# Attention with top-2 expert routing, feed-forward and two layer norms

A Trainium2 kernel in raw Bass, and a series of changes to it. Each change is traced through the code, then its result is given.

Five engine programs are generated over one list of ticks, and each engine issues its own share of every tick in program order; ticks order nothing between engines, only semaphores do. For each of eight batches attention and routing come first, then gpsimd scatters its token rows into the DRAM buffers `xs`, where 46 tiles of 256 rows are run through the experts. For each tile sync reads an expert number and a row from `tab`, loads rows into `XT` and weights from `ws` into one of five `W` slots; tensor, scalar and vector pass each tile through as two units, using three PSUM banks by turns. At the end gpsimd gathers the expert outputs into `yc`, and vector and scalar combine and normalize them in `F[b % 4]`. Counted waits on semaphores such as `s_h`, `s_relu`, `s_n0` and `s_cent` order every hand-over.

## The inputs

The reference program's inputs, by name, type and shape:

~~~text
L0_attn_x: float32 [8, 512, 128]
L0_attn_w_qkv: float32 [128, 384]
L0_attn_w_out: float32 [128, 128]
L0_attn_b_out: float32 [128]
L0_attn_mask_logits: float32 [5]
L0_ffn_Wr: float32 [8, 128]
L0_ffn_br: float32 [8]
L0_ffn_W1: float32 [8, 512, 128]
L0_ffn_b1: float32 [8, 512]
L0_ffn_W2: float32 [8, 128, 512]
L0_ffn_b2: float32 [8, 128]
L0_ffn_gamma: float32 [128]
L0_ffn_beta: float32 [128]
~~~

## The kernel

This version passes the check below. Parts that the changes do not touch are left out, as marked.

~~~python
from contextlib import ExitStack
import numpy as np
import concourse.bass as bass
from concourse import mybir
from concourse.alu_op_type import AluOpType as ALU
ACT = mybir.ActivationFunctionType
F32 = mybir.dt.float32
F32R = mybir.dt.float32r
BF16 = mybir.dt.bfloat16
I32 = mybir.dt.int32
U32 = mybir.dt.uint32
X = mybir.AxisListType.X
NB = 8
SCALE = 1.0 / np.sqrt(8.0)
EPS = 1e-5
MAGIC = 0x5F3759DF
HS = 32
STEPS = HS * NB
LAG = 15
T_XIN, T_Q, T_K, T_FIRST, T_HALF, T_V, T_MX = -40, -36, -34, -25, 4, 13, 11
T_PV = LAG + 3
T_OE = T_PV + 7
T_OL, T_REC, T_RB, T_XB = T_OE + 26, T_OE + 30, T_OE + 32, T_OE + 33
T_NORM, T_OUT, T_LN, T_NEWT = 60, 64, 66, 68
T_X1, T_ROUTE, T_GAP, T_W, T_ONE = 71, 73, 74, 76, 76
T_RANK, T_SEND = 78, 80
T_TABLE, T_BETA = T_RANK + 3, T_SEND + 10
T_FILL, SPARE_AT = 10, (121, 153)
GROUPS = ((0, 6), (6, 8))
TR, RP = 256, 2
TILES = [(2 * 512 * (hi - lo) + 8 * (TR - 1)) // TR for lo, hi in GROUPS]
SPARE = [n - 2 * 512 * (hi - lo) // TR for n, (lo, hi) in zip(TILES, GROUPS)]
REGION = [512 * (hi - lo) for lo, hi in GROUPS]
ALL_TILES = sum(TILES)
UNITS = 2 * ALL_TILES
GROUP_OF = [0] * 6 + [1] * 2
T_B = STEPS + 2
D_Y = 3
Y_FREE = -(-(STEPS + T_PV + 1 - T_B - D_Y) // 2)
T_XT, T_LOAD, T_YE, T_ZT = -3, -9, 2 + D_Y, 3 + D_Y
C_AT = [T_B + 2 * (TILES[0] - 1) + T_ZT + 4 + 5 * k for k in range(6)]
C_AT += [max(C_AT[5] + 17, T_B + 2 * (ALL_TILES - 1) + T_ZT + 2) + 3 * k for k in range(2)]
C_STAGES = ("load", "sum", "sd0", "rs0", "norm0", "gam", "res", "sd1", "rs1", "norm1", "store")
C_APART = [dict(zip(C_STAGES, at)) for at in ((0, 8, 9, 10, 11, 14, 16, 17, 18, 19, 21),
                                              (0, 1, 1, None, None, None, 2, 3, 3, 4, 5))]
G_END = C_AT[7] + 6
XB, WB, ZB = 4, 5, 3
class Once:
    def __init__(self, engine):
        self.engine, self.passed = engine, {}
    def wait_ge(self, sem, n):
        if n > self.passed.get(id(sem), 0):
            self.engine.wait_ge(sem, n)
            self.passed[id(sem)] = n
def batch_at(G, offset):
    b, rest = divmod(G - offset, HS)
    return b if rest == 0 and 0 <= b < NB else None
def group_at(G, offset):
    n, rest = divmod(G - offset, 8)
    return n if rest == 0 and 0 <= n < 4 * NB else None
def tile_at(G, offset):
    i, rest = divmod(G - T_B - offset, 2)
    return i if rest == 0 and 0 <= i < ALL_TILES else None
def step_at(G, offset):
    u = G - offset
    return u if 0 <= u < STEPS else None
TICKS = range(T_XIN, G_END)
def ring_order():
    uses = []
    for G in TICKS:
        u = step_at(G, LAG)
        if u is not None:
            uses += [("t", 2 * u), ("t", 2 * u + 1)]
        for name, at in (("q", T_Q), ("k", T_K), ("v", T_V)):
            if batch_at(G, at) is not None:
                uses.append((name, batch_at(G, at)))
        if group_at(G, T_MX) is not None:
            uses.append(("mx", group_at(G, T_MX)))
        for half in range(2):
            if batch_at(G, T_OUT + half) is not None:
                uses.append(("out", 2 * batch_at(G, T_OUT + half) + half))
        if batch_at(G, T_RANK) is not None:
            uses.append(("rank", batch_at(G, T_RANK)))
        if tile_at(G, T_XT) is not None:
            uses.append(("x", tile_at(G, T_XT)))
        if tile_at(G, T_ZT) is not None:
            uses.append(("z", tile_at(G, T_ZT)))
    return uses
def final_at(G, stage):
    return [b for b in range(NB) if C_APART[b // 6][stage] is not None and G == C_AT[b] + C_APART[b // 6][stage]]
USES = ring_order()
PLACE = {use: n for n, use in enumerate(USES)}
def build_program(nc, x, xT, wqkvT, wv, w_outT, b_out, mlog, wrT, br, w1T, w2T, biasT, gamma, beta,
                  basis, center, ident_c, tri_c, base_c, table_c, betaT, out):
    with ExitStack() as ctx:
        def sb(name, shape, dt=F32):
            return ctx.enter_context(nc.sbuf_tensor(name, shape, dt))
        def psum(name, shape):
            return ctx.enter_context(nc.psum_tensor(name, shape, F32))
        def sem(name):
            return ctx.enter_context(nc.semaphore(name))
        def sems(name, n):
            return [sem(f"{name}{i}") for i in range(n)]
        def dram(name, shape, dt=F32):
            return nc.dram_tensor(name, shape, dt, kind="Internal").ap()
# ... lines 106 to 136 left out
        CW = sb("CW", [128, 136])
# ... lines 138 to 149 left out
        TC = sb("TC", [128, 12 + 64 + 31 + 8])
        fill = sb("fill", [128, 512])
        QK = [sb(f"QK{i}", [128, 4, 2, 512], F32R) for i in range(2)]
        P = sb("P", [128, 12, 512])
        X1 = sb("X1", [128, 8, 4, 128])
        bias = sb("bias", [128, 8, 5])
        W = [sb(f"W{i}", [128, 2053], F32R) for i in range(WB)]
        BT = [w[:, 2048:2053].bitcast(F32) for w in W]
        rw = sb("rw", [128, 2, 1024])
        Vp = [sb(f"V{i}", [128, 1040]) for i in range(2)]
        V = [v[:, 0:1024].rearrange("p (t h d) -> p t h d", t=4, h=16) for v in Vp]
        xTs = [sb(f"xTs{i}", [128, 512]) for i in range(4)]
        xTb = sb("xTb", [128, 512])
# ... lines 163 to 165 left out
        M = [sb(f"M{i}", [128, 4, 128], F32R) for i in range(2)]
        QT = [sb(f"QT{i}", [128, 512], F32R) for i in range(3)]
# ... lines 168 to 171 left out
        R = [sb(f"R{i}", [128, 4, 136]) for i in range(2)]
# ... lines 173 to 187 left out
        XT = [sb(f"XT{i}", [128, RP, 128]) for i in range(XB)]
# ... lines 189 to 202 left out
        F = [pf[:, 3072 + 512 * i:3072 + 512 * i + 512].rearrange("p (t d) -> p t d", t=4) for i in range(4)]
        bs = Oe[:].rearrange("p a b -> p (a b)")
        wqk_t, cm = Oc[:, 0:256], Oc[:, 256:384]
        qk_dram = [dram(f"qk_dram{i}", (3, 128, 2, 512)) for i in range(2)]
        o_dram = [dram(f"o_dram{i}", (16, 32, 512)) for i in range(2)]
        r_dram = [dram(f"r_dram{i}", (16, 512)) for i in range(2)]
        ws = dram("ws", (8, 128, 2064))
        xs = [dram(f"xs{i}", (8 * REGION[i] + TR * SPARE[i], 128)) for i in range(2)]
        out_v = out.rearrange("b (t p) d -> b p t d", p=128)
        thr, lower, iota, iota8 = TC[:, 0:12], TC[:, 12:76], TC[:, 76:107], TC[:, 107:115]
        def rows(ap_row, n=128):
            return ap_row.partition_broadcast(n)
        def over(ap):
            return ap.unsqueeze(2).to_broadcast([128, 4, 8])
        def over_t(ap, n, t=4):
            return ap.unsqueeze(1).to_broadcast([128, t, n])
        freed_by = {"t": s_exp, "q": s_qc, "k": s_qc, "v": s_vs, "mx": s_qt, "out": s_r, "rank": s_base,
                    "x": s_xl, "z": s_z}
        def freed(use):
            name, n = use
            if name in "qk" and n == 0:
                return s_q0lo, 1 + (name == "k")
            count = {"q": 2 * n - 1, "k": 2 * n, "rank": n + 2}.get(name, n + 1)
            return freed_by[name], count
        def bank(name, n):
            return psT[PLACE[name, n] % 3]
        def head_v(b, kt, h):
            return Vp[b % 2][:, 256 * kt + 16 * h:256 * kt + 16 * h + 32]
        def h_bank(n):
            return (psS[0][:, 0, :], psS[0][:, 1, :], psS[1][:, 0, :])[n % 3]
        def y_bank(i):
            return psO[:, 0:TR] if i >= Y_FREE and (i - Y_FREE) % 2 == 0 else psS[1][:, 1, 0:TR]
        def sync_program():
# ... lines 236 to 251 left out
            sp.dma_start(brs[:], rows(br)).then_inc(d_rest, 16)
            sp.dma_start(bT[:], betaT).then_inc(d_rest, 16)
            sp.dma_start(base0[:].rearrange("p g e -> p (g e)"), rows(base_c)).then_inc(d_rest, 16)
            sp.dma_start(TC[:], rows(table_c)).then_inc(d_rest, 16)
            sp.dma_start(ga[:], rows(gamma)).then_inc(d_rest, 16)
            sp.dma_start(be[:], rows(beta)).then_inc(d_rest, 16)
            row, expert = [None] * ALL_TILES, None
            for G in TICKS:
                b = batch_at(G, T_XIN)
                if b is not None and b >= 2:
                    if b >= 4:
                        o.wait_ge(s_xtb, b - 3)
                    sp.dma_start(xTs[b % 4][:], xT[:, 512 * b:512 * b + 512]).then_inc(d_x[b % 4], 16)
# ... lines 265 to 294 left out
                if (G - 14) % 16 == 0 and 0 <= e < 8:
                    o.wait_ge(s_wlo, 2 * e + 2)
                    sp.dma_start(ws[e][:, 0:2048], W[e % WB][:, 0:2048].bitcast(F32)).then_inc(d_ws, 16)
                    if e < 6:
                        sp.dma_start(rw[:, e % 2, 0:512], w1T[:, 512 * e + 1024:512 * e + 1536]
# ... lines 300 to 304 left out
                if G == 58:
                    o.wait_ge(s_b2, 1)
                    sp.dma_start(ws[:, :, 2048:2053].rearrange("e p c -> p e c"), bias[:]).then_inc(d_bias, 16)
                if G in SPARE_AT:
                    i = SPARE_AT.index(G)
# ... lines 310 to 349 left out
                if i is not None:
# ... lines 351 to 357 left out
                        o.wait_ge(d_fill, 32)
                        for b in range(lo, hi):
                            o.wait_ge(d_fb[b % 4], 16 * (b // 4 + 1))
                    if i == 0:
                        o.wait_ge(d_ws, 128)
                        o.wait_ge(d_bias, 32)
                    expert = sp.value_load(tab[k][0:1, 0, n:n + 1], min_val=0, max_val=7)
                    row[i] = sp.value_load(tab[k][0:1, 1, n:n + 1], min_val=0, max_val=8 * REGION[k] + TR * SPARE[k] - TR)
                    if i >= XB:
                        o.wait_ge(p_x, i - XB + 1)
                    sp.dma_start(XT[i % XB][:].rearrange("p r c -> p (r c)"),
                                 xs[k][bass.ds(row[i], TR), :].rearrange("(p r) c -> p (r c)", r=RP)
                                 ).then_inc(d_xb[i % XB], 16)
                    if i >= WB:
                        o.wait_ge(s_y, 2 * (i - WB) + 2)
                        o.wait_ge(s_ye, i - WB + 1)
                    sp.dma_start(W[i % WB][:].bitcast(F32),
                                 ws[bass.ds(expert, 1), :, 0:2053].rearrange("o p c -> p (o c)")).then_inc(d_w[i % WB], 16)
                i = tile_at(G, T_ZT + 1)
                if i is not None:
                    k = 0 if i < TILES[0] else 1
                    o.wait_ge(s_z, i + 1)
                    sp.dma_start(xs[k][bass.ds(row[i], TR), :].rearrange("(p r) c -> p (r c)", r=RP),
                                 zt[i % ZB][:].rearrange("p r c -> p (r c)")).then_inc(d_yd[i % ZB], 16)
# ... lines 382 to 384 left out
            for i in range(4):
                o.wait_ge(d_fin[i], 16 * NB // 4)
        def tensor_program():
            o = Once(pe)
            def take(name, n):
                v = PLACE[name, n]
                if v >= 3:
                    o.wait_ge(*freed(USES[v - 3]))
                return psT[v % 3]
            o.wait_ge(s_zero, 1)
            pe.matmul(psO[:], On[:, 0:128], On[:], start=True, stop=True).then_inc(s_fold, 1)
            o.wait_ge(s_cm, 5)
            o.wait_ge(d_first, 48)
            pe.matmul(psS[0][:, 0, 0:128], wqk_t[:, 0:128], cm, start=True, stop=True)
            pe.matmul(psS[0][:, 0, 128:256], wqk_t[:, 128:256], cm, start=True, stop=True).then_inc(s_fold, 1)
            for G in TICKS:
                if G == T_K + 1:
                    o.wait_ge(d_out_w, 64)
                    pe.matmul(psS[0][:, 1, 0:8], CW[:, 0:128], wrs[:], start=True, stop=True).then_inc(s_fold, 1)
                    o.wait_ge(s_set, 3)
                    pe.matmul(psS[1][:, 0, 0:136], woT[:], CW[:], start=True, stop=True).then_inc(s_fold, 1)
                    o.wait_ge(s_set, 4)
                u, v = step_at(G, 0), step_at(G, LAG)
                if v is not None:
# ... lines 409 to 413 left out
                    r = slice(64 * vp, 64 * vp + 32)
                    pe.matmul(take("t", 2 * v)[:], vk[r], vq[r], start=True, stop=True).then_inc(s_t, 1)
                if u is not None:
                    b, m = divmod(u, HS)
# ... lines 418 to 422 left out
                    for j in (2 * p, 2 * p + 1):
                        r = slice(32 * j, 32 * j + 32)
                        pe.matmul(psS[u % 2][:, j % 2, :], q[r], k[r], start=True, stop=True).then_inc(s_s, 1)
                if v is not None:
                    r = slice(64 * vp + 32, 64 * vp + 64)
                    pe.matmul(take("t", 2 * v + 1)[:], vk[r], vq[r], start=True, stop=True).then_inc(s_t, 1)
                u = step_at(G, T_PV)
                if u is not None:
# ... lines 431 to 452 left out
                if b is not None:
                    o.wait_ge(d_v, 16)
                    ps = take("v", b)
                    for t in range(4):
                        mm = pe.matmul(ps[:, 128 * t:128 * t + 128], xTs[b % 4][:, 128 * t:128 * t + 128], wvs[:],
                                       start=True, stop=True)
                    mm.then_inc(p_v, 1)
                n = group_at(G, T_MX)
                if n is not None:
# ... lines 462 to 467 left out
                    for t in range(4):
                        mm = pe.matmul(ps[:, 128 * t:128 * t + 128], M[n % 2][:, t, :], identR[:], start=False,
                                       stop=t == 3)
                    mm.then_inc(p_mx, 1)
                for half in range(2):
                    b = batch_at(G, T_OUT + half)
                    if b is not None:
# ... lines 475 to 477 left out
                        for t in range(2):
                            c = slice(256 * half + 128 * t, 256 * half + 128 * t + 128)
                            pe.matmul(ps[:, 136 * t:136 * t + 136], On[:, c], woX[:], start=True, stop=False)
                            mm = pe.matmul(ps[:, 136 * t:136 * t + 136], xTb[:, c], CW[:], start=False, stop=True)
                        mm.then_inc(p_out, 1)
                b = batch_at(G, T_RANK)
                if b is not None:
# ... lines 485 to 488 left out
                    for s in range(1, 5):
                        mm = pe.matmul(ps[:, 8 * s:40], ones[:], m01[b % 2][:, 0:40 - 8 * s], start=False, stop=s == 4)
                    mm.then_inc(p_rank, 1)
                i = tile_at(G, T_XT)
                if i is not None:
# ... lines 494 to 496 left out
                    for r in range(RP):
                        mm = pe.transpose(ps[:, 128 * r:128 * r + 128], XT[i % XB][:, r, 0:128], ident[:])
                    mm.then_inc(p_x, 1)
                n = G - T_B
                if 0 <= n < UNITS:
                    i, half = divmod(n, 2)
                    o.wait_ge(s_xl, i + 1)
                    o.wait_ge(d_w[i % WB], 16 * (i // WB + 1))
                    o.wait_ge(s_max, STEPS)
                    if n >= 3:
                        o.wait_ge(s_relu, 2 * (n - 2))
                    for m in range(2):
                        c = 2 * half + m
                        bank_c = h_bank(n)[:, TR * m:TR * m + TR]
                        wh, wl = W[i % WB][:, 128 * c:128 * c + 128], W[i % WB][:, 512 + 128 * c:512 + 128 * c + 128]
                        pe.matmul(bank_c, wh, xl[i % 2], start=True, stop=False)
                        pe.matmul(bank_c, wl, xh[i % 2], start=False, stop=False)
                        mm = pe.matmul(bank_c, wh, xh[i % 2], start=False, stop=True)
                    mm.then_inc(s_h, 1)
                n = G - T_B - D_Y
                if 0 <= n < UNITS:
                    i, half = divmod(n, 2)
                    o.wait_ge(s_hl, n + 1)
                    if half == 0:
                        if i == Y_FREE:
                            o.wait_ge(s_oe, 4 * NB)
                        if i < Y_FREE:
                            o.wait_ge(s_ye, i)
                        else:
                            o.wait_ge(s_ye, i - 1)
                    for m in range(2):
# ... lines 528 to 533 left out
                        mm = pe.matmul(y_bank(i), wh, high, start=False, stop=c == 3)
                    mm.then_inc(s_y, 1)
                i = tile_at(G, T_ZT)
                if i is not None:
                    o.wait_ge(s_ye, i + 1)
                    ps = take("z", i)
                    for r in range(RP):
                        mm = pe.transpose(ps[:, 128 * r:128 * r + 128], yT[i % 2][:, 128 * r:128 * r + 128], ident[:])
                    mm.then_inc(p_z, 1)
        def scalar_program():
            o = Once(act)
# ... lines 545 to 549 left out
            for G in TICKS:
# ... lines 551 to 608 left out
                i = tile_at(G, T_XT)
                if i is not None:
                    o.wait_ge(p_x, i + 1)
                    if i < 2:
                        o.wait_ge(s_t, 2 * (STEPS - HS))
                    else:
                        o.wait_ge(s_h, 2 * (i - 1))
                    act.copy(xh[i % 2], bank("x", i)[:, 0:TR]).then_inc(s_xh, 1)
                i = tile_at(G, T_YE)
                if i is not None:
                    o.wait_ge(s_y, 2 * i + 2)
                    if i >= 2:
                        o.wait_ge(p_z, i - 1)
                    act.activation(yT[i % 2], y_bank(i), ACT.Identity, bias=BT[i % WB][:, 4:5]).then_inc(s_ye, 1)
                n = G - T_B
                if 0 <= n < UNITS:
                    i, half = divmod(n, 2)
                    if n < 3:
                        o.wait_ge(s_wlo, 16)
                    else:
                        o.wait_ge(s_hl, n - 2)
                    o.wait_ge(s_h, n + 1)
                    for m in range(2):
                        c = 2 * half + m
                        act.activation(hF[n % 3][:, TR * m:TR * m + TR], h_bank(n)[:, TR * m:TR * m + TR], ACT.Relu,
                                       bias=BT[i % WB][:, c:c + 1]).then_inc(s_relu, 1)
                i = tile_at(G, T_ZT)
                if i is not None:
                    o.wait_ge(p_z, i + 1)
                    if i >= ZB:
                        o.wait_ge(d_yd[i % ZB], 16 * (i // ZB))
                    act.copy(zt[i % ZB][:].rearrange("p r c -> p (r c)"), bank("z", i)[:, 0:TR]).then_inc(s_z, 1)
                for b in final_at(G, "norm0"):
                    f = F[b % 4]
                    o.wait_ge(s_nm[0], b + 1)
                    for t in range(4):
                        act.activation(f[:, t, :], f[:, t, :], ACT.Identity, bias=cnm[0][:, t:t + 1],
                                       scale=crs[0][:, t:t + 1]).then_inc(s_n0, 1)
                for k in range(2):
                    for b in final_at(G, ("sd0", "sd1")[k]):
# ... lines 649 to 651 left out
                for b in final_at(G, "norm1"):
                    f = F[b % 4]
                    o.wait_ge(s_nm[1], b + 1)
                    for t in range(4):
                        act.activation(f[:, t, :], f[:, t, :], ACT.Identity, bias=cnm[1][:, t:t + 1],
                                       scale=crs[1][:, t:t + 1]).then_inc(s_fin, 1)
        def vector_program():
# ... lines 659 to 668 left out
            o.wait_ge(d_first, 48)
            dve.tensor_scalar(cm, bs[:, 0:128], ml[:, 0:1], None, ALU.mult).then_inc(s_cm, 1)
            for f in range(1, 5):
                o.wait_ge(s_cm, f)
                dve.scalar_tensor_tensor(out=cm, in0=bs[:, 128 * f:128 * f + 128], scalar=ml[:, f:f + 1], in1=cm,
                                         op0=ALU.mult, op1=ALU.add).then_inc(s_cm, 1)
            for G in TICKS:
                u = step_at(G, 0)
# ... lines 677 to 730 left out
                if b is not None:
# ... lines 732 to 736 left out
                    for c in range(2):
                        dve.tensor_tensor(oh[:, c], over(idf[:, :, c]), over_t(iota8, 8), ALU.is_equal).then_inc(s_oh, 1)
                b = batch_at(G, T_W)
                if b is not None:
# ... lines 741 to 744 left out
                    o.wait_ge(s_wa, 2 * b + 1)
                    dve.tensor_tensor(wt[:, b, 1, :], gap[:, 1, :], wt[:, b, 0, :], ALU.mult).then_inc(s_wa, 1)
                b = batch_at(G, T_RANK)
                if b is not None:
# ... lines 749 to 751 left out
                    dve.tensor_tensor(pos[:], bank("rank", b)[:, 0:32].rearrange("p (t e) -> p t e", t=4),
                                      over_t(base[:, k, :], 8), ALU.add).then_inc(s_pos, 1)
                    o.wait_ge(s_pos, 5 * b + 1)
                    dve.tensor_tensor(base[:, k, :], bank("rank", b)[:, 32:40], base[:, k, :], ALU.add).then_inc(s_base, 1)
# ... lines 756 to 759 left out
                    o.wait_ge(s_pos, 5 * b + 3)
                    dve.tensor_copy(posi[:, b].rearrange("p c t -> p (c t)"), posf[:]).then_inc(s_pos, 2)
                for k in range(2):
                    if G == HS * (GROUPS[k][1] - 1) + T_TABLE:
                        table(o, k)
                i = tile_at(G, T_XT)
                if i is not None:
                    o.wait_ge(s_xh, i + 1)
                    dve.tensor_tensor(xl[i % 2], bank("x", i)[:, 0:TR], xh[i % 2], ALU.subtract).then_inc(s_xl, 1)
                n = G - T_B
                if 0 <= n < UNITS:
# ... lines 771 to 776 left out
                for b in final_at(G, "sum"):
# ... lines 778 to 782 left out
                    def first(t):
                        o.wait_ge(d_yc[4 * (b % 3) + t], 32 * (b // 3 + 1))
                        dve.scalar_tensor_tensor(out=f[:, t, :], in0=y[:, 0, t, :], scalar=wt[:, b, 0, t:t + 1],
                                                 in1=X1[:, b, t, :], op0=ALU.mult, op1=ALU.add).then_inc(s_f, 1)
                    def second(t, n):
                        o.wait_ge(s_f, 8 * b + n)
                        dve.scalar_tensor_tensor(out=f[:, t, :], in0=y[:, 1, t, :], scalar=wt[:, b, 1, t:t + 1],
                                                 in1=f[:, t, :], op0=ALU.mult, op1=ALU.add).then_inc(s_f, 1)
                    def stats(t, n):
                        o.wait_ge(s_f, 8 * b + n)
                        dve.bn_stats(cst[0][:, t, :], f[:, t, :]).then_inc(s_cbn[0], 1)
                    if b < 6:
                        for t in range(4):
                            first(t)
                        for t in range(4):
                            second(t, t + 1)
                        for t in range(4):
                            stats(t, 5 + t)
                    else:
                        for t in range(4):
                            first(t)
                            second(t, 2 * t + 1)
                            stats(t, 2 * t + 2)
                    o.wait_ge(s_cbn[0], 4 * b + 4)
                    if b:
                        o.wait_ge(s_sd[0], b)
                        o.wait_ge(s_nm[0], min(b, 6))
                    if b == 7:
                        o.wait_ge(s_cent, 4 * b)
                    for t in range(4):
                        dve.bn_aggr(cmv[0][:, t, :], cst[0][:, t, :]).then_inc(s_cmv[0], 1)
                for b in final_at(G, "rs0"):
                    o.wait_ge(s_sd[0], b + 1)
                    if b:
                        o.wait_ge(s_n0, 4 * b)
                    dve.reciprocal(crs[0][:], csd[0][:]).then_inc(s_crs[0], 1)
                    o.wait_ge(s_crs[0], b + 1)
                    dve.scalar_tensor_tensor(out=cnm[0][:], in0=cmv[0][:, :, 0], scalar=-1.0, in1=crs[0][:],
                                             op0=ALU.mult, op1=ALU.mult).then_inc(s_nm[0], 1)
                for b in final_at(G, "res"):
                    f = F[b % 4]
                    if b < 6:
                        o.wait_ge(s_cent, 4 * b + 4)
                        dve.tensor_tensor(f, f, X1[:, b], ALU.add).then_inc(s_f2, 4)
                    else:
                        o.wait_ge(s_sd[0], b + 1)
                        if b == 6:
                            o.wait_ge(s_n0, 24)
                        else:
                            o.wait_ge(s_f2, 4 * b)
                        dve.reciprocal(crs[0][:], csd[0][:]).then_inc(s_crs[0], 1)
                        o.wait_ge(s_cmv[0], 4 * b + 4)
                        for t in range(4):
                            dve.scalar_tensor_tensor(out=f[:, t, :], in0=f[:, t, :], scalar=cmv[0][:, t, 0:1], in1=ga[:],
                                                     op0=ALU.subtract, op1=ALU.mult).then_inc(s_cent, 1)
                        o.wait_ge(s_crs[0], b + 1)
                        for t in range(4):
                            o.wait_ge(s_cent, 4 * b + t + 1)
                            dve.scalar_tensor_tensor(out=f[:, t, :], in0=f[:, t, :], scalar=crs[0][:, t:t + 1],
                                                     in1=X1[:, b, t, :], op0=ALU.mult, op1=ALU.add).then_inc(s_f2, 1)
                    for t in range(4):
                        o.wait_ge(s_f2, 4 * b + t + 1)
                        dve.bn_stats(cst[1][:, t, :], f[:, t, :]).then_inc(s_cbn[1], 1)
                    o.wait_ge(s_cbn[1], 4 * b + 4)
                    if b:
                        o.wait_ge(s_nm[1], b)
                        o.wait_ge(s_sd[1], b)
                    for t in range(4):
                        dve.bn_aggr(cmv[1][:, t, :], cst[1][:, t, :]).then_inc(s_cmv[1], 1)
                for b in final_at(G, "rs1"):
# ... lines 853 to 857 left out
                    dve.scalar_tensor_tensor(out=cnm[1][:], in0=cmv[1][:, :, 0], scalar=-1.0, in1=crs[1][:],
                                             op0=ALU.mult, op1=ALU.mult).then_inc(s_nm[1], 1)
        def table(o, k):
            nt_k, region = TILES[k], REGION[k]
# ... lines 862 to 864 left out
            def done(n):
                o.wait_ge(s_tcount, before + n)
# ... lines 867 to 875 left out
            dve.tensor_tensor(tcmp[:, 0:8, 0:8], lower.rearrange("p (a b) -> p a b", a=8), over_t(nt_e[:], 8, 8),
                              ALU.mult).then_inc(s_tcount, 1)
            done(4)
            dve.tensor_reduce(end_e[:], tcmp[:, 0:8, 0:8], X, ALU.add).then_inc(s_tcount, 1)
            done(5)
            dve.tensor_tensor(tcmp[:, 0:nt_k, 0:8], iota[:, 0:nt_k].unsqueeze(2).to_broadcast([128, nt_k, 8]),
                              over_t(end_e[:], 8, nt_k), ALU.is_ge).then_inc(s_tcount, 1)
            done(6)
            dve.tensor_reduce(tsum[:, 0, 0:nt_k], tcmp[:, 0:nt_k, 0:8], X, ALU.add).then_inc(s_tcount, 1)
# ... lines 885 to 889 left out
            done(9)
            dve.tensor_scalar(tab[k][:, 0, 0:nt_k], tsum[:, 0, 0:nt_k], 7.0, None, ALU.min).then_inc(s_tab, 1)
            dve.tensor_tensor(tsum[:, 1, 0:nt_k], iota[:, 0:nt_k], tsum[:, 1, 0:nt_k], ALU.subtract).then_inc(s_tcount, 1)
            dve.tensor_scalar(tsum[:, 0, 0:nt_k], tsum[:, 0, 0:nt_k], float(region), None, ALU.mult).then_inc(s_tcount, 1)
# ... lines 894 to 897 left out
        def gpsimd_program():
# ... lines 899 to 910 left out
            for G in TICKS:
# ... lines 912 to 938 left out
                if (G - 3) % 8 == 0 and 0 <= e < 8:
                    o.wait_ge(d_raw[e % 2], 32 * (e // 2 + 1))
                    if e >= WB:
                        o.wait_ge(d_ws, 16 * (e - WB + 1))
                    raw, hi = rw[:, e % 2, 512 * k:512 * k + 512], W[e % WB][:, 1024 * k:1024 * k + 512]
                    pool.tensor_copy(hi, raw).then_inc(s_whi, 1)
# ... lines 945 to 955 left out
                if b is not None:
# ... lines 957 to 959 left out
                    if b:
                        o.wait_ge(p_out, 2 * b)
                    pool.tensor_tensor(On[:], Oc[:], Dr[:], ALU.mult).then_inc(s_on, 1)
                b = next((batch_at(G, T_NEWT + k) for k in range(3) if batch_at(G, T_NEWT + k) is not None), None)
                if b is not None:
                    if batch_at(G, T_NEWT) is not None:
                        newton_done = 15 * b + 3
                    o.wait_ge(s_rs, newton_done)
                    pool.tensor_tensor(nt[:], rs[:], rs[:], ALU.mult).then_inc(s_rs, 1)
                    o.wait_ge(s_rs, newton_done + 1)
                    pool.tensor_tensor(nt[:], nt[:], ve[:], ALU.mult).then_inc(s_rs, 1)
                    o.wait_ge(s_rs, newton_done + 2)
                    pool.tensor_scalar(nt[:], nt[:], -0.5, 1.5, ALU.mult, ALU.add).then_inc(s_rs, 1)
                    o.wait_ge(s_rs, newton_done + 3)
                    pool.tensor_tensor(rs[:], rs[:], nt[:], ALU.mult).then_inc(s_rs, 1)
                    newton_done += 4
                b = batch_at(G, T_X1)
                if b is not None:
                    o.wait_ge(s_rs, 15 * b + 15)
                    if b:
                        o.wait_ge(s_idx, 4 * b)
                    pool.tensor_tensor(lg[:], R[b % 2][:, :, 128:136], over(rs[:]), ALU.mult).then_inc(s_lg, 1)
                    o.wait_ge(s_lg, 2 * b + 1)
                    pool.tensor_tensor(lg[:], lg[:], over_t(brs[:], 8), ALU.add).then_inc(s_lg, 1)
                    pool.tensor_tensor(X1[:, b], R[b % 2][:, :, 0:128],
                                       rs[:].unsqueeze(2).to_broadcast([128, 4, 128]), ALU.mult).then_inc(s_x1, 1)
                b = batch_at(G, T_ONE)
                if b is not None:
                    o.wait_ge(s_oh, 2 * b + 2)
                    if b >= 2:
                        o.wait_ge(p_rank, b - 1)
                    o.wait_ge(s_ones, 7)
                    pool.tensor_tensor(m01[b % 2][:, 0:32].rearrange("p (t e) -> p t e", t=4), oh[:, 0], oh[:, 1], ALU.add
                                       ).then_inc(s_one, 2)
                for n in range(8):
                    b = batch_at(G, T_SEND + n)
                    if b is not None:
                        k = GROUP_OF[b]
                        o.wait_ge(s_pos, 5 * b + 5)
                        o.wait_ge(s_x1, b + 1)
                        o.wait_ge(d_fb[b % 4], 16 * (b // 4 + 1))
                        q, c = divmod(n, 2)
                        pool.indirect_dma_start(
                            xs[k], bass.IndirectOffsetOnAxis(posi[:, b, c, q:q + 1], 0),
                            X1[:, b, q, :], None).then_inc(d_send[b % 2], 16)
                b = batch_at(G, T_BETA)
                if b is not None:
                    o.wait_ge(d_rest, 112)
                    o.wait_ge(d_send[b % 2], 128 * (b // 2 + 1))
                    pool.tensor_tensor(X1[:, b], X1[:, b], over_t(be[:], 128), ALU.add).then_inc(s_x1b, 1)
                for b in final_at(G, "gam"):
                    o.wait_ge(s_n0, 4 * b + 4)
                    pool.tensor_tensor(F[b % 4], F[b % 4], over_t(ga[:], 128), ALU.mult).then_inc(s_cent, 4)
                for b in range(NB):
                    t0 = G - C_AT[b]
                    some = range(t0, t0 + 1) if b < 6 else range(0, 4 if t0 == 0 else 0)
                    for t in some:
                        if not 0 <= t < 4:
                            continue
                        if t == 0:
                            last = TILES[0] if b < 6 else ALL_TILES
                            for k in range(ZB):
                                o.wait_ge(d_yd[k], 16 * len([i for i in range(last) if i % ZB == k]))
                            if b >= 3:
                                o.wait_ge(s_f, 8 * (b - 2))
                        for c in range(2):
                            pool.indirect_dma_start(
                                yc[b % 3][:, c, t, :], None, xs[GROUP_OF[b]],
                                bass.IndirectOffsetOnAxis(posi[:, b, c, t:t + 1], 0)).then_inc(d_yc[4 * (b % 3) + t], 16)
        sync_program()
        tensor_program()
        scalar_program()
        vector_program()
        gpsimd_program()
def _constants():
# ... lines 1035 to 1053 left out
def kernel(**inputs):
# ... lines 1055 to 1081 left out
    args = [nc.dram_tensor(n, v.shape, mybir.dt.from_np(v.dtype), kind="ExternalInput").ap() for n, v in arrays.items()]
    args.append(nc.dram_tensor("out_dram", (8, 512, 128), F32, kind="ExternalOutput").ap())
# ... lines 1084 to 1087 left out
~~~

## The check

Each version is built for the chip and then run in the instruction-level simulator with its race detector on. The run must end, and the outputs must be finite and agree with the reference within bounds. A version can fail by a data race (a PSUM bank conflict among them), a semaphore race, a deadlock, NaN or inf, wrong values, a read of memory that it has not written, or a refusal by the build. The simulator fills memory that was never written with NaN and refuses most reads of bytes that still belong to an earlier tile.

## Change 1, to the kernel above

~~~diff
--- before.py
+++ after.py
@@ -23,8 +23,8 @@
 T_OL, T_REC, T_RB, T_XB = T_OE + 26, T_OE + 30, T_OE + 32, T_OE + 33
 T_NORM, T_OUT, T_LN, T_NEWT = 60, 64, 66, 68
 T_X1, T_ROUTE, T_GAP, T_W, T_ONE = 71, 73, 74, 76, 76
-T_RANK, T_SEND = 78, 80
-T_TABLE, T_BETA = T_RANK + 3, T_SEND + 10
+T_RANK = 78
+T_TABLE = T_RANK + 3
 T_FILL, SPARE_AT = 10, (121, 153)
 GROUPS = ((0, 6), (6, 8))
 TR, RP = 256, 2
@@ -34,15 +34,15 @@
 ALL_TILES = sum(TILES)
 UNITS = 2 * ALL_TILES
 GROUP_OF = [0] * 6 + [1] * 2
+SENDS = [(HS * b + 80, 1 if b in (5, 7) else 2) for b in range(NB)]
 T_B = STEPS + 2
 D_Y = 3
 Y_FREE = -(-(STEPS + T_PV + 1 - T_B - D_Y) // 2)
-T_XT, T_LOAD, T_YE, T_ZT = -3, -9, 2 + D_Y, 3 + D_Y
+T_XT, T_LOAD, T_WLOAD, T_YE, T_ZT = -3, -9, -4, 2 + D_Y, 3 + D_Y
 C_AT = [T_B + 2 * (TILES[0] - 1) + T_ZT + 4 + 5 * k for k in range(6)]
-C_AT += [max(C_AT[5] + 17, T_B + 2 * (ALL_TILES - 1) + T_ZT + 2) + 3 * k for k in range(2)]
-C_STAGES = ("load", "sum", "sd0", "rs0", "norm0", "gam", "res", "sd1", "rs1", "norm1", "store")
-C_APART = [dict(zip(C_STAGES, at)) for at in ((0, 8, 9, 10, 11, 14, 16, 17, 18, 19, 21),
-                                              (0, 1, 1, None, None, None, 2, 3, 3, 4, 5))]
+C_AT += [max(C_AT[5] + 14, T_B + 2 * (ALL_TILES - 1) + T_ZT + 2) + 3 * k for k in range(2)]
+C_STAGES = ("load", "sum", "sd0", "rs0", "norm0", "res", "sd1", "rs1", "norm1", "store")
+C_APART = [dict(zip(C_STAGES, at)) for at in ((0, 8, 9, 10, 11, 13, 14, 15, 16, 18), (0, 1, 1, None, None, 2, 3, 3, 4, 5))]
 G_END = C_AT[7] + 6
 XB, WB, ZB = 4, 5, 3
 class Once:
@@ -255,7 +255,7 @@
             sp.dma_start(TC[:], rows(table_c)).then_inc(d_rest, 16)
             sp.dma_start(ga[:], rows(gamma)).then_inc(d_rest, 16)
             sp.dma_start(be[:], rows(beta)).then_inc(d_rest, 16)
-            row, expert = [None] * ALL_TILES, None
+            row, expert = [None] * ALL_TILES, [None] * ALL_TILES
             for G in TICKS:
                 b = batch_at(G, T_XIN)
                 if b is not None and b >= 2:
@@ -361,18 +361,20 @@
                     if i == 0:
                         o.wait_ge(d_ws, 128)
                         o.wait_ge(d_bias, 32)
-                    expert = sp.value_load(tab[k][0:1, 0, n:n + 1], min_val=0, max_val=7)
+                    expert[i] = sp.value_load(tab[k][0:1, 0, n:n + 1], min_val=0, max_val=7)
                     row[i] = sp.value_load(tab[k][0:1, 1, n:n + 1], min_val=0, max_val=8 * REGION[k] + TR * SPARE[k] - TR)
                     if i >= XB:
                         o.wait_ge(p_x, i - XB + 1)
                     sp.dma_start(XT[i % XB][:].rearrange("p r c -> p (r c)"),
                                  xs[k][bass.ds(row[i], TR), :].rearrange("(p r) c -> p (r c)", r=RP)
                                  ).then_inc(d_xb[i % XB], 16)
+                i = next((i for i in range(ALL_TILES) if G == T_B + 2 * i + (T_LOAD if i < WB else T_WLOAD)), None)
+                if i is not None:
                     if i >= WB:
                         o.wait_ge(s_y, 2 * (i - WB) + 2)
                         o.wait_ge(s_ye, i - WB + 1)
                     sp.dma_start(W[i % WB][:].bitcast(F32),
-                                 ws[bass.ds(expert, 1), :, 0:2053].rearrange("o p c -> p (o c)")).then_inc(d_w[i % WB], 16)
+                                 ws[bass.ds(expert[i], 1), :, 0:2053].rearrange("o p c -> p (o c)")).then_inc(d_w[i % WB], 16)
                 i = tile_at(G, T_ZT + 1)
                 if i is not None:
                     k = 0 if i < TILES[0] else 1
@@ -822,6 +824,8 @@
                 for b in final_at(G, "res"):
                     f = F[b % 4]
                     if b < 6:
+                        o.wait_ge(s_n0, 4 * b + 4)
+                        dve.tensor_tensor(f, f, over_t(ga[:], 128), ALU.mult).then_inc(s_cent, 4)
                         o.wait_ge(s_cent, 4 * b + 4)
                         dve.tensor_tensor(f, f, X1[:, b], ALU.add).then_inc(s_f2, 4)
                     else:
@@ -991,9 +995,9 @@
                     o.wait_ge(s_ones, 7)
                     pool.tensor_tensor(m01[b % 2][:, 0:32].rearrange("p (t e) -> p t e", t=4), oh[:, 0], oh[:, 1], ALU.add
                                        ).then_inc(s_one, 2)
-                for n in range(8):
-                    b = batch_at(G, T_SEND + n)
-                    if b is not None:
+                for b in range(NB):
+                    n, rest = divmod(G - SENDS[b][0], SENDS[b][1])
+                    if rest == 0 and 0 <= n < 8:
                         k = GROUP_OF[b]
                         o.wait_ge(s_pos, 5 * b + 5)
                         o.wait_ge(s_x1, b + 1)
@@ -1002,14 +1006,11 @@
                         pool.indirect_dma_start(
                             xs[k], bass.IndirectOffsetOnAxis(posi[:, b, c, q:q + 1], 0),
                             X1[:, b, q, :], None).then_inc(d_send[b % 2], 16)
-                b = batch_at(G, T_BETA)
+                b = next((b for b in range(NB) if G == SENDS[b][0] + 7 * SENDS[b][1] + 3), None)
                 if b is not None:
                     o.wait_ge(d_rest, 112)
                     o.wait_ge(d_send[b % 2], 128 * (b // 2 + 1))
                     pool.tensor_tensor(X1[:, b], X1[:, b], over_t(be[:], 128), ALU.add).then_inc(s_x1b, 1)
-                for b in final_at(G, "gam"):
-                    o.wait_ge(s_n0, 4 * b + 4)
-                    pool.tensor_tensor(F[b % 4], F[b % 4], over_t(ga[:], 128), ALU.mult).then_inc(s_cent, 4)
                 for b in range(NB):
                     t0 = G - C_AT[b]
                     some = range(t0, t0 + 1) if b < 6 else range(0, 4 if t0 == 0 else 0)
~~~

The change moves the gamma multiply of the early batches from gpsimd to vector, spaces the row sends by a SENDS table, loads later weight tiles at T_WLOAD, and shortens the final stages. Two things are to be checked: whether expert[i] still holds its tile's value when the later load into W reads it, and whether s_n0 and s_cent order every access to F[b % 4] around the multiply.

`expert[i] = sp.value_load(...)` runs at tick `T_B + 2i - 9`. For `i < WB` the load of `W[i % WB]` follows in that tick. For later tiles it stands at `T_B + 2i - 4`, after the value loads of tiles i + 1 and i + 2. Those write their own list entries, so entry i still holds tile i's expert. The load waits for `s_y` at `2 * (i - WB) + 2` and `s_ye` at `i - WB + 1`; the slot's previous tile raises them at ticks `T_B + 2i - 6` and `T_B + 2i - 5` of tensor and scalar, so the slot is free and the wait can be met.

In "norm0" scalar rewrites `F[b % 4]` with four activations, which brings `s_n0` to 4b + 4. Vector waits for that count, multiplies by `ga` and adds 4 to `s_cent`; its next wait, 4b + 4, holds back the add of `X1[:, b]`. gpsimd's multiply is removed, so `s_cent` gains 4 per batch and stands at 24 when batch 6 begins counting from 25. `bn_stats` waits on `s_f2` after the add. Each access is ordered, and each early batch is scaled once.

Verdict: it passes the check.

Result: the version passed the check.

## Change 2, to the kernel above

~~~diff
--- before.py
+++ after.py
@@ -822,6 +822,8 @@
                 for b in final_at(G, "res"):
                     f = F[b % 4]
                     if b < 6:
+                        o.wait_ge(s_n0, 4 * b + 4)
+                        dve.tensor_tensor(f, f, over_t(ga[:], 128), ALU.mult).then_inc(s_cent, 4)
                         o.wait_ge(s_cent, 4 * b + 4)
                         dve.tensor_tensor(f, f, X1[:, b], ALU.add).then_inc(s_f2, 4)
                     else:
~~~

The change adds a multiply of F[b % 4] by ga, with its own wait on s_n0 and increment of s_cent, to the vector engine's "res" stage for batches below 6. Two things are to be checked: whether each batch's F[b % 4] is scaled by ga exactly once with its accesses ordered, and whether s_cent rises by the 4 per batch that its waits count on.

Scalar's "norm0" rewrites `F[b % 4]` and leaves `s_n0` at 4b + 4. gpsimd's "gam" stage is still present: it waits for `s_n0` at 4b + 4, multiplies `F[b % 4]` by `ga` in place and adds 4 to `s_cent`. The new vector line waits for the same `s_n0` count and multiplies the same buffer in place. For batch 0 the count 4 releases both. Vector's wait on `s_cent` stands only after its multiply. The stage offsets 14 and 16 order nothing, since the two lie in separate instruction streams, and the Trainium skill's big-picture page says that engines synchronize only through semaphores. So vector reads `F[0]` while gpsimd may still be writing it: a data race in the first "res" stage.

`s_cent` now gains 8 per early batch. The wait for 4b + 4 can be met by vector's own increments, so it no longer shows that gpsimd has finished. Each early batch is also scaled by `ga` twice, which is a second fault in the values; the unordered access comes first, because it lies in the multiply itself, before any output is formed.

Verdict: it fails with a data race.

Result: the version failed with a data race.

~~~text
RaceCondition: Single-core race (core 0)
READ(P) without proper synchronization with prior op WRITE(P) which is Pool instruction #383, but this READ is only synchronized with Pool instructions through #349.
Prior Instruction I-12177 :  PL TensorTensor out=[dt.float32@P_set+3072:[[6144, 128], [1, 512]]] in=[dt.float32@P_set+3072:[[6144, 128], [1, 512]], dt.float32@ga_set:[[128, 128], [0, 4], [1, 128]]] op=AluOpType.mult  update:S[s_cent]+=4
Current Instruction I-10825 : DVE TensorTensor out=[dt.float32@P_set+3072:[[6144, 128], [1, 512]]] in=[dt.float32@P_set+3072:[[6144, 128], [1, 512]], dt.float32@ga_set:[[128, 128], [0, 4], [1, 128]]] op=AluOpType.mult  update:S[s_cent]+=4
~~~

## Change 3, to the kernel above

~~~diff
--- before.py
+++ after.py
@@ -511,8 +511,7 @@
                         wh, wl = W[i % WB][:, 128 * c:128 * c + 128], W[i % WB][:, 512 + 128 * c:512 + 128 * c + 128]
                         pe.matmul(bank_c, wh, xl[i % 2], start=True, stop=False)
                         pe.matmul(bank_c, wl, xh[i % 2], start=False, stop=False)
-                        mm = pe.matmul(bank_c, wh, xh[i % 2], start=False, stop=True)
-                    mm.then_inc(s_h, 1)
+                        pe.matmul(bank_c, wh, xh[i % 2], start=False, stop=True).then_inc(s_h, 1)
                 n = G - T_B - D_Y
                 if 0 <= n < UNITS:
                     i, half = divmod(n, 2)
@@ -612,7 +611,7 @@
                     if i < 2:
                         o.wait_ge(s_t, 2 * (STEPS - HS))
                     else:
-                        o.wait_ge(s_h, 2 * (i - 1))
+                        o.wait_ge(s_h, 4 * (i - 1))
                     act.copy(xh[i % 2], bank("x", i)[:, 0:TR]).then_inc(s_xh, 1)
                 i = tile_at(G, T_YE)
                 if i is not None:
@@ -627,9 +626,9 @@
                         o.wait_ge(s_wlo, 16)
                     else:
                         o.wait_ge(s_hl, n - 2)
-                    o.wait_ge(s_h, n + 1)
                     for m in range(2):
                         c = 2 * half + m
+                        o.wait_ge(s_h, 2 * n + m + 1)
                         act.activation(hF[n % 3][:, TR * m:TR * m + TR], h_bank(n)[:, TR * m:TR * m + TR], ACT.Relu,
                                        bias=BT[i % WB][:, c:c + 1]).then_inc(s_relu, 1)
                 i = tile_at(G, T_ZT)
~~~

The change increments s_h after each of a unit's two accumulation groups and lets each Relu activation wait for its own group. Two things are to be checked: whether scalar may read one half of h_bank(n) while tensor may still be writing the other half of that bank, and whether every wait on s_h counts two increments per unit.

`h_bank(n)` is one 512-element fp32 slice of `psS`, 2048 bytes per partition, which is one PSUM bank. Half m occupies columns `TR * m` to `TR * m + TR` with `TR` = 256, so both halves share the bank on all 128 partitions. In unit 0 tensor runs three matmuls for m = 0, raises `s_h` to 1, and goes on to three matmuls into columns 256:512 with no wait between. Scalar's first Relu waits for `s_h` only at `2 * n + m + 1` = 1 and then reads columns 0:256. Nothing orders that read against the second group's writes. The Trainium skill's PSUM page says that two engines on one bank and quadrant at once collide even at disjoint columns, and that the hardware does not arbitrate. The conflict arises in unit 0, and a chip would be harmed too.

The counts agree: each unit raises `s_h` by two, the Relu waits for `2 * n + m + 1`, and the copy into `xh[i % 2]` waits for `4 * (i - 1)`, the four groups of each tile through i - 2. The fault lies in the shared bank alone.

Verdict: it fails with a data race.

Result: the version failed with a data race.

~~~text
PsumBankConflict: PSUM bank conflict (core 0): Activation READ(psS0) and the earlier PE WRITE(psS0) both use PSUM bank 0, partitions 0-31, and nothing orders them: the earlier instruction is PE instruction #2268 and engine Activation is only synchronized with PE instructions through #2265. Two engines may not access one 2048-byte PSUM bank within the same 32-partition quadrant at the same time, reads included and whether or not their bytes overlap (here partitions 0-127 on PE and 0-127 on Activation): the bank is one single-ported RAM per partition and the hardware does not arbitrate. On trn2 the NEFF runs to completion and NRT reports TRAINIUM_NC_ERROR_TYPE_PSUM_COLLISION (NRT_EXEC_COMPLETED_WITH_ERR, code 1004), a colliding read can return corrupted data and a colliding Activation or DVE write is mostly dropped; measured for every pairing of a PE write, an Activation read or write and a DVE read or write in one block, clean across quadrants and across banks. Order the two with a semaphore wait, or put them on different banks. (neuron-cc's scheduler fences such pairs, in a pass concourse does not run; Tile serializes the accesses to each PSUM bank.)
[cut]
~~~
